# Sharing the copy of the transposed row maxima into stackQ between the Scalar and Vector engines

A Trainium2 kernel in raw Bass, reviewed for correctness before it was run.

## The reference

~~~python
import numpy as np
import jax
import jax.numpy as jnp
def _softmax(x, axis=-1):
    return jax.nn.softmax(x, axis=axis)
def _gelu(x):
    return jax.nn.gelu(x, approximate=True)
def _silu(x):
    return jax.nn.silu(x)
def _sigmoid(x):
    return jax.nn.sigmoid(x)
def _layernorm(x, axis=-1, eps=1e-05):
    m = jnp.mean(x, axis=axis, keepdims=True)
    v = jnp.var(x, axis=axis, keepdims=True)
    return (x - m) / jnp.sqrt(v + eps)
def _scatter_add(tgt, idx, src, axis=0):
    return tgt.at[idx].add(src)
def _segment_sum(src, seg, n):
    return jax.ops.segment_sum(src, seg, n)
kernel_name = 'mk_decoder_preln_d1_seqx_r4_7b2e3e'
def setup_inputs(seed: int=0):
    np.random.seed(seed)
    _w = jnp.asarray
    def _rec_inputs():
        import jax
        import jax.numpy as jnp
        _rk = jax.random.key(seed)
        x = 7.22e-05 + 1 * jax.random.normal(jax.random.fold_in(_rk, 1), (4, 512, 512), jnp.float32)
        _lenS = 512 - jax.random.randint(jax.random.fold_in(_rk, 7), (4,), 0, max(1, 512 // 4) + 1, jnp.int32)
        _lenS2 = 1601 - jax.random.randint(jax.random.fold_in(_rk, 8), (4,), 0, max(1, 1601 // 4) + 1, jnp.int32)
        _ctx_512P = jax.random.normal(jax.random.fold_in(_rk, 11), (4, 16, 128), jnp.float32)
        _ctx_512c = jax.random.dirichlet(jax.random.fold_in(_rk, 511), 0.3 * jnp.ones((16,), jnp.float32), (4, 1601))
        _ctx_512t = jnp.einsum('bsk,bkd->bsd', _ctx_512c, _ctx_512P)
        _ctx_512t = _ctx_512t * jax.lax.rsqrt(jnp.mean(jnp.square(_ctx_512t)) + 1e-12) * 0.953939
        ctx_512 = -0.000514642 + 1.00011 * (_ctx_512t + 0.3 * jax.random.normal(jax.random.fold_in(_rk, 611), (4, 1601, 128), jnp.float32))
        return (x, ctx_512)
    x, ctx_512 = _rec_inputs()
    def _L0_attn_setup():
        import jax, jax.numpy as jnp
        import numpy as np
        HIDDEN = 512
        NUM_HEADS = 16
        HEAD_DIM = HIDDEN // NUM_HEADS
        WORLD_SIZE = 4
        BATCH = 1
        SEQ_SHARD = 512
        def _ring_attention(q, k, v):
            B, H, S, D = q.shape
            scale = 1.0 / np.sqrt(D)
            output_acc = jnp.zeros_like(q)
            max_score = jnp.full((B, H, S, 1), -jnp.inf, dtype=q.dtype)
            sum_exp = jnp.zeros((B, H, S, 1), dtype=q.dtype)
            for _ in range(WORLD_SIZE):
                scores = jnp.einsum('bhsd,bhtd->bhst', q, k) * scale
                new_max = jnp.max(scores, axis=-1, keepdims=True)
                combined_max = jnp.maximum(max_score, new_max)
                old_scale = jnp.exp(max_score - combined_max)
                new_scale = jnp.exp(new_max - combined_max)
                new_exp = jnp.exp(scores - new_max)
                sum_exp = sum_exp * old_scale + jnp.sum(new_exp, axis=-1, keepdims=True) * new_scale
                output_acc = output_acc * old_scale + jnp.einsum('bhst,bhtd->bhsd', new_exp, v) * new_scale
                max_score = combined_max
            return output_acc / sum_exp
        key = jax.random.key(seed)
        ks = jax.random.split(key, 9)
        s = 1.0 / np.sqrt(HIDDEN)
        return {'hidden_states': jax.random.normal(ks[0], (BATCH, SEQ_SHARD, HIDDEN), jnp.float32), 'wq': jax.random.normal(ks[1], (HIDDEN, HIDDEN), jnp.float32) * s, 'bq': jax.random.normal(ks[2], (HIDDEN,), jnp.float32) * s, 'wk': jax.random.normal(ks[3], (HIDDEN, HIDDEN), jnp.float32) * s, 'bk': jax.random.normal(ks[4], (HIDDEN,), jnp.float32) * s, 'wv': jax.random.normal(ks[5], (HIDDEN, HIDDEN), jnp.float32) * s, 'bv': jax.random.normal(ks[6], (HIDDEN,), jnp.float32) * s, 'wo': jax.random.normal(ks[7], (HIDDEN, HIDDEN), jnp.float32) * s, 'bo': jax.random.normal(ks[8], (HIDDEN,), jnp.float32) * s}
    _L0_attn_all = _L0_attn_setup()
    _L0_attn_in = {k: v for k, v in _L0_attn_all.items() if k in ('wq', 'bq', 'wk', 'bk', 'wv', 'bv', 'wo', 'bo')}
    del _L0_attn_all
    def _L0_xattn_setup():
        import jax, jax.numpy as jnp
        import numpy as np
        B, S, H, NH, L = (2, 512, 512, 16, 128)
        HD = H // NH
        key = jax.random.key(seed)
        k1, k2, k3, k4, k5 = jax.random.split(key, 5)
        scale = 0.02
        return {'q': jax.random.normal(k1, (B, S, H), dtype=jnp.float32), 'latent_kv': jax.random.normal(k2, (B, S, L), dtype=jnp.float32), 'Wq': jax.random.normal(k3, (H, H), dtype=jnp.float32) * scale, 'Wkv_expand': jax.random.normal(k4, (2 * H, L), dtype=jnp.float32) * scale, 'Wout': jax.random.normal(k5, (H, H), dtype=jnp.float32) * scale}
    _L0_xattn_all = _L0_xattn_setup()
    _L0_xattn_in = {k: v for k, v in _L0_xattn_all.items() if k in ('Wq', 'Wkv_expand', 'Wout')}
    del _L0_xattn_all
    def _L0_ffn_setup():
        import jax, jax.numpy as jnp
        import numpy as np
        L, N, E, H, K = (512, 8, 512, 2048, 8)
        key = jax.random.key(seed)
        ks = jax.random.split(key, 6)
        return {'x': jax.random.normal(ks[0], (L, N, E), dtype=jnp.float32), 'proj1': jax.random.normal(ks[1], (H, E), dtype=jnp.float32) * 0.02, 'proj1_bias': jax.random.normal(ks[2], (H,), dtype=jnp.float32) * 0.02, 'proj2': jax.random.normal(ks[3], (E, H), dtype=jnp.float32) * 0.02, 'proj2_bias': jax.random.normal(ks[4], (E,), dtype=jnp.float32) * 0.02, 'gate_w': jax.random.normal(ks[5], (E, K), dtype=jnp.float32)}
    _L0_ffn_all = _L0_ffn_setup()
    _L0_ffn_in = {k: v for k, v in _L0_ffn_all.items() if k in ('proj1', 'proj1_bias', 'proj2', 'proj2_bias', 'gate_w')}
    del _L0_ffn_all
    return {'x': x, 'ctx_512': ctx_512, 'L0_attn_wq': _L0_attn_in['wq'], 'L0_attn_bq': _L0_attn_in['bq'], 'L0_attn_wk': _L0_attn_in['wk'], 'L0_attn_bk': _L0_attn_in['bk'], 'L0_attn_wv': _L0_attn_in['wv'], 'L0_attn_bv': _L0_attn_in['bv'], 'L0_attn_wo': _L0_attn_in['wo'], 'L0_attn_bo': _L0_attn_in['bo'], 'L0_xattn_Wq': _L0_xattn_in['Wq'], 'L0_xattn_Wkv_expand': _L0_xattn_in['Wkv_expand'], 'L0_xattn_Wout': _L0_xattn_in['Wout'], 'L0_ffn_proj1': _L0_ffn_in['proj1'], 'L0_ffn_proj1_bias': _L0_ffn_in['proj1_bias'], 'L0_ffn_proj2': _L0_ffn_in['proj2'], 'L0_ffn_proj2_bias': _L0_ffn_in['proj2_bias'], 'L0_ffn_gate_w': _L0_ffn_in['gate_w']}
def reference(x, ctx_512, L0_attn_wq, L0_attn_bq, L0_attn_wk, L0_attn_bk, L0_attn_wv, L0_attn_bv, L0_attn_wo, L0_attn_bo, L0_xattn_Wq, L0_xattn_Wkv_expand, L0_xattn_Wout, L0_ffn_proj1, L0_ffn_proj1_bias, L0_ffn_proj2, L0_ffn_proj2_bias, L0_ffn_gate_w):
    import jax
    import jax.numpy as jnp
    def _L0_attn_ref(hidden_states, wq, bq, wk, bk, wv, bv, wo, bo):
        import jax, jax.numpy as jnp
        import numpy as np
        HIDDEN = 512
        NUM_HEADS = 16
        HEAD_DIM = HIDDEN // NUM_HEADS
        WORLD_SIZE = 4
        BATCH = 1
        SEQ_SHARD = 512
        def _ring_attention(q, k, v):
            B, H, S, D = q.shape
            scale = 1.0 / np.sqrt(D)
            output_acc = jnp.zeros_like(q)
            max_score = jnp.full((B, H, S, 1), -jnp.inf, dtype=q.dtype)
            sum_exp = jnp.zeros((B, H, S, 1), dtype=q.dtype)
            for _ in range(WORLD_SIZE):
                scores = jnp.einsum('bhsd,bhtd->bhst', q, k) * scale
                new_max = jnp.max(scores, axis=-1, keepdims=True)
                combined_max = jnp.maximum(max_score, new_max)
                old_scale = jnp.exp(max_score - combined_max)
                new_scale = jnp.exp(new_max - combined_max)
                new_exp = jnp.exp(scores - new_max)
                sum_exp = sum_exp * old_scale + jnp.sum(new_exp, axis=-1, keepdims=True) * new_scale
                output_acc = output_acc * old_scale + jnp.einsum('bhst,bhtd->bhsd', new_exp, v) * new_scale
                max_score = combined_max
            return output_acc / sum_exp
        B, S, _ = hidden_states.shape
        q = hidden_states @ wq.T + bq
        k = hidden_states @ wk.T + bk
        v = hidden_states @ wv.T + bv
        split = lambda t: t.reshape(B, S, NUM_HEADS, HEAD_DIM).transpose(0, 2, 1, 3)
        attn = _ring_attention(split(q), split(k), split(v))
        attn = attn.transpose(0, 2, 1, 3).reshape(B, S, HIDDEN)
        return attn @ wo.T + bo
    def _L0_xattn_ref(q, latent_kv, Wq, Wkv_expand, Wout):
        import jax, jax.numpy as jnp
        import numpy as np
        B, S, H, NH, L = (2, 512, 512, 16, 128)
        HD = H // NH
        b, sq, _ = q.shape
        sk = latent_kv.shape[1]
        qp = q @ Wq.T
        kv = latent_kv @ Wkv_expand.T
        k, v = jnp.split(kv, 2, axis=-1)
        qh = qp.reshape(b, sq, NH, HD).transpose(0, 2, 1, 3)
        kh = k.reshape(b, sk, NH, HD).transpose(0, 2, 1, 3)
        vh = v.reshape(b, sk, NH, HD).transpose(0, 2, 1, 3)
        inv_sqrt_d = 1.0 / jnp.sqrt(jnp.float32(HD))
        scores = jnp.einsum('bhqd,bhkd->bhqk', qh, kh) * inv_sqrt_d
        causal = jnp.tril(jnp.ones((sq, sk), dtype=bool))
        scores = jnp.where(causal, scores, jnp.finfo(scores.dtype).min)
        attn = jax.nn.softmax(scores, axis=-1)
        out = jnp.einsum('bhqk,bhkd->bhqd', attn, vh)
        out = out.transpose(0, 2, 1, 3).reshape(b, sq, H)
        return out @ Wout.T
    def _L0_ffn_ref(x, proj1, proj1_bias, proj2, proj2_bias, gate_w):
        import jax, jax.numpy as jnp
        import numpy as np
        L, N, E, H, K = (512, 8, 512, 2048, 8)
        dst = jnp.argmax(jnp.einsum('lne,ek->lnk', x, gate_w), axis=-1)
        h = jax.nn.gelu(jnp.einsum('lne,he->lnh', x, proj1) + proj1_bias, approximate=False)
        out = jnp.einsum('lnh,eh->lne', h, proj2) + proj2_bias
        del dst
        return out
    x = x + _L0_attn_ref(_layernorm(x, axis=-1), L0_attn_wq, L0_attn_bq, L0_attn_wk, L0_attn_bk, L0_attn_wv, L0_attn_bv, L0_attn_wo, L0_attn_bo)
    x = x + _L0_xattn_ref(_layernorm(x, axis=-1), ctx_512, L0_xattn_Wq, L0_xattn_Wkv_expand, L0_xattn_Wout)
    x = x + _L0_ffn_ref(_layernorm(x, axis=-1), L0_ffn_proj1, L0_ffn_proj1_bias, L0_ffn_proj2, L0_ffn_proj2_bias, L0_ffn_gate_w)
    return x
_drawn_inputs = setup_inputs
def setup_inputs(seed=0):
    import zlib
    import numpy as np
    out = dict(_drawn_inputs(seed))
    spreads = {}
    factors = {'L0_attn_bq': 8.0,
     'L0_attn_bk': 64.0,
     'L0_xattn_Wq': 25.251,
     'L0_ffn_proj1_bias': 5.396,
     'L0_ffn_proj2_bias': 3.045}
    for name, (base, spread) in spreads.items():
        noise = np.random.default_rng([zlib.crc32(name.encode()), seed]).standard_normal(out[name].shape)
        drawn = base * np.exp(spread * noise) if base else spread * noise
        out[name] = jnp.asarray(drawn.astype(out[name].dtype))
    for name, factor in factors.items():
        out[name] = (out[name] * factor).astype(out[name].dtype)
    return out
~~~

## The kernel before

This version passed the check below.

Parts that the change does not touch are left out, as marked.

~~~python
from contextlib import ExitStack
import concourse.bass as bass
from concourse import mybir
F32 = mybir.dt.float32
F32R = mybir.dt.float32r
BF16 = mybir.dt.bfloat16
ALU = mybir.AluOpType
ACT = mybir.ActivationFunctionType
AX = mybir.AxisListType
P = 128
BATCH = 4
SEQ = 512
DIM = 512
HEAD = 32
LATENT = 128
HIDDEN = 2048
KT = DIM // P
GROUPS = 4
HPG = 4
SELF, CROSS = 0, 1
WQ, WK, WV, WO = range(4)
WKV2, WO2, WQ2 = 0, 1, 2
CTX_SLICE = 2
CHUNKS = HIDDEN // P
CHUNK = 2 * DIM
CHUNK_ORDER = [6, 7, 4, 5, 0, 1, 2, 3] + list(range(8, CHUNKS))
STACK = 3 * HEAD
SCALE = float(HEAD) ** -0.5
EPS = 1e-5
MASKED = -1e30
LOWEST = -3e38
EARLY = 6
FIRST_UPS = 4
CHUNKS_AHEAD = EARLY - FIRST_UPS
SMALL = 5
DMA = 16
UNITS = 2 * BATCH * GROUPS
FIRST_CROSS = BATCH * GROUPS
LAST = 2 * BATCH - 1
STORED = 2 * DMA
# ... lines 41 to 46 left out
T_FILLS = {SELF: [(k, h, 1) for k in range(KT) for h in range(HPG)],
           CROSS: [(k, h, heads) for k, heads in ((0, 1), (1, 1), (2, 2), (3, 4)) for h in range(0, HPG, heads)]}
S_FILLS = {SELF: [(q, h, 1) for h in range(HPG) for q in range(KT)],
# ... lines 50 to 56 left out
HALF = SEQ // 2
# ... lines 58 to 65 left out
ADD_HEADS = {SELF: 1, CROSS: 2}
# ... lines 67 to 71 left out
BANKS = 8
FREED = dict(T=0.11, S=0.83, M=2.33, G=1.3, R=4.16, O=5.65)
FIRST_PIECES, AFTER_TURN = ((0.75, 16.95), 3)
RAW_PLACES = ((0, 0.01, 5.17, 11.56), (14.3, 22.85), (31.55,), (3.64, 24.47, 17.66, 13.33), (13.15,))
TAIL = 1
FIRST_RAW = 12
CONSTS = 11
CHUNK_PLACES = [(25, (2.12, 13.03)), (26, (5.91, 10.57)), (28, (6.61, 7.41)), (28, (13.83, 14.58)), (29, (10.94, 19.45)), (30, (9.47, 16.47))]
PLACES = {
# ... lines 81 to 145 left out
FILL = {
# ... lines 147 to 155 left out
PARTIAL = ((30, 7.12, 0), (30, 8.89, 1), (31, 9.81, 2))
# ... lines 157 to 168 left out
def pe_order(u):
# ... lines 170 to 175 left out
    for j, (k, h, _) in enumerate(T_FILLS[layer_of(u)]):
        first, step = places["scores"][k]
        work.append((first + h * step, "scores", j, 0))
    work += [(place, "values", k, 0) for k, place in enumerate(places["values"])]
    if u + 1 < UNITS:
        first, middle, last = places["maxima"]
        sizes = [heads * (keys(u + 1, q) + P) for q, _, heads in S_FILLS[layer_of(u + 1)]]
        for j in range(len(sizes)):
            part = 2 * sum(sizes[:j]) / sum(sizes[:-1])
            work.append((first + (middle - first) * min(part, 1) + (last - middle) * max(part - 1, 0), "max", j, 0))
        work.append((body + 1.0, "turn", u + 1, 0))
    else:
        work += spread([("up", i, k) for i in range(2) for k in range(KT)], 1.0, 13.0)
    work += [(place + t, "partial", t, piece) for unit, place, piece in PARTIAL if unit == u for t in (0, 1)]
    work.append((body + 2.0, "sums", 0, 0))
    fill = []
    for use in FILL[layer_of(u)][g]:
# ... lines 193 to 227 left out
PROLOGUE = [("xT", 0, t) for t in range(KT)] + [("Q", 0), ("K", 0), ("V", 0, 0), ("V", 0, 1), ("Q", 1), ("K", 1)]
EPILOGUE = [("Wo", LAST, t) for t in range(KT)]
PE_ORDER = {u: pe_order(u) for u in range(-1, UNITS)}
def act_order(u):
    places = PLACES[layer_of(u)][u % GROUPS]
    work = []
    for place, what, which, piece in PE_ORDER[u]:
        _, _, last = use_of(u, what, which, piece)
        if what in ("scores", "turn"):
            work.append((place, what, which))
        elif last and what in ("Q", "K", "xT"):
            work.append((place + 0.2, what, which))
        if what == "xT":
            work.append((place - (2.5 if which < 2 else 1.5), "norm", which))
    if u > 0:
        work.append((places["output"], "output", u - 1))
    return sorted(work, key=lambda item: item[0])
def dve_order(u):
    b, g = divmod(u, GROUPS)
    places = PLACES[layer_of(u)][g]
    work = []
    for place, what, which, piece in PE_ORDER[u]:
        _, _, last = use_of(u, what, which, piece)
        if what == "max":
            work.append((place, what, which))
        elif what == "sums" and u == UNITS - 1:
            work.append((place + 0.2, "divide", u))
        elif last:
            work.append((place + (0.9 if what in ("Q", "K", "xT") else 0.3), what, which))
    if u > 0:
        work.append((places["divide"], "divide", u - 1))
    if u >= 0 and g == GROUPS - 1 and b < LAST:
        work += [(places["stats"] + t * 0.1, "stats", t) for t in range(KT)] + [(places["stats"] + 0.5, "moments", 0)]
    return sorted(work, key=lambda item: item[0])
def sp_order(u):
    work = []
    for place, what, which, piece in PE_ORDER[u]:
        if what == "scores" and T_FILLS[layer_of(u)][which][:2] == (1, HPG - 1):
            work.append((place + 0.2, "load", False))
        elif what == "scores" and which == len(T_FILLS[layer_of(u)]) - 1:
            work.append((place + 0.2, "load", True))
        elif what in ("Q", "K") and use_of(u, what, which, piece)[2]:
            work.append((place + 1.5, what, 0))
    return sorted(work, key=lambda item: item[0])
SP_ORDER = {u: sp_order(u) for u in range(UNITS - 2)}
ACT_ORDER = {u: act_order(u) for u in range(-1, UNITS)}
DVE_ORDER = {u: dve_order(u) for u in range(-1, UNITS)}
# ... lines 275 to 284 left out
USES, FULL, DONE, HIGHS = bank_uses()
# ... lines 286 to 289 left out
def fill_of(u, what, which, piece):
    if what == "scores":
        return ("T", u, which), True, True
    if what == "max":
        return ("S", u + 1, which), True, True
    if what == "turn":
        return ("M", which), True, True
    if what == "values":
# ... lines 298 to 305 left out
def bank_fills():
# ... lines 307 to 310 left out
    bank, before, user, opened, free = {}, {}, {}, set(), {n: (-9, n) for n in range(BANKS)}
    for u, place, name, opens, closes in fills:
        if opens:
            n = min((free[n], n) for n in free if n not in opened)[1]
# ... lines 315 to 319 left out
        if closes and name[0] != "H":
            if name[:2] != ("Wo", LAST):
                opened.discard(n)
            later = name[0] in "OR" and u + 1 < UNITS
            start = (u + 1, PLACES[layer_of(u + 1)][(u + 1) % GROUPS]["divide"]) if later else (u, place)
            free[n] = (start[0], start[1] + FREED[name[0] if name[0] in FREED else "G"])
    acc = [bank["H", i] for i in range(FIRST_UPS)]
# ... lines 327 to 330 left out
BANK, BEFORE, ACC_BANKS, F_BANKS, H_BANKS, H_BEFORE = bank_fills()
def decoder_layer(nc, x, ctxT, wT, bq, bk, bv, bo, wq2T, wkv2T, wo2T, p1T, b1, p2T, b2, out, scratch):
# ... lines 333 to 335 left out
    with ctx:
        def sem(name):
            return ctx.enter_context(nc.semaphore(name))
        def sb(name, shape, dt, scope=ctx):
            return scope.enter_context(nc.sbuf_tensor(name, shape, dt))
# ... lines 341 to 360 left out
        bkc = sb("bkc", [P, GROUPS], F32)
        m_cols = sb("m_cols", [P, KT, STACK + HPG], F32)
        V_odd = sb("V_odd", [P, KT, DIM], F32)
        oTH_more = sb("oTH_more", [P, SEQ], F32R)
        oTL_more = sb("oTL_more", [P, SEQ], F32R)
        attn = ExitStack()
        WH = sb("WH", [P, 4, KT, DIM], F32R, attn)
        stackQ = sb("stackQ", [P, 2, HPG, SEQ], F32R, attn)
        stackK = sb("stackK", [P, 2, HPG, SEQ], F32R, attn)
        WL = sb("WL", [P, 4, KT, DIM], F32R, attn)
        PT = sb("PT", [P, 8, SEQ], F32, attn)
# ... lines 372 to 374 left out
        V = sb("V", [P, KT, DIM], F32, attn)
        P_sum = sb("P_sum", [P, HPG, SEQ], F32, attn)
        attn.close()
        ffn = ExitStack()
        FH = sb("FH", [P, CHUNKS, CHUNK], F32R, ffn)
        FL = sb("FL", [P, CHUNKS, CHUNK], F32R, ffn)
# ... lines 381 to 386 left out
        ffn.close()
        oT = P_sum[:, HPG - 1, :]
        bv_b, bo_b = raw[:, 0:DIM], raw[:, DIM:CHUNK]
        stH, stL = (stage[:, 0, :], stage[:, 2, :]), (stage[:, 1, :], stage[:, 3, :])
        PS = ctx.enter_context(nc.psum_tensor("PS", [P, 8, 512], F32))
# ... lines 392 to 398 left out
        w_ready = sem("w_ready")
        ident_ready = sem("ident_ready")
        rows_ready = sem("rows_ready")
        raw_loaded = [sem("raw_loaded0"), sem("raw_loaded1")]
        raw_high = sem("raw_high")
        raw_split = sem("raw_split")
        spare_done = sem("spare_done")
        stats_done = sem("stats_done")
        mv_done = sem("mv_done")
        veps_done = sem("veps_done")
        rstd_done = sem("rstd_done")
        shift_done = sem("shift_done")
        xn_done = sem("xn_done")
        bo_added = sem("bo_added")
        g_full = sem("g_full")
        g_high = sem("g_high")
        g_done = sem("g_done")
        stack_early = [sem("stack_early0"), sem("stack_early1")]
        stack_late = [sem("stack_late0"), sem("stack_late1")]
        m_full = sem("m_full")
        m_copied = sem("m_copied")
        s_full = sem("s_full")
        s_done = sem("s_done")
        t_full = sem("t_full")
        p_ready = sem("p_ready")
        p_used = sem("p_used")
        p_added = sem("p_added")
        zeroed = sem("zeroed")
        r_done = sem("r_done")
        o_done = sem("o_done")
        oH_done = sem("oH_done")
        oL_done = sem("oL_done")
        fw_loaded = [sem("fw_loaded0"), sem("fw_loaded1")]
        fwH_ready = sem("fwH_ready")
        fw_ready = sem("fw_ready")
        f_full = sem("f_full")
        f_high = sem("f_high")
        f_done = sem("f_done")
        h_full = sem("h_full")
        h_gelu = sem("h_gelu")
        h_high = sem("h_high")
        h_ready = sem("h_ready")
        h_used = sem("h_used")
# ... lines 442 to 445 left out
        def G(name):
            return PS[:, BANK[name], :]
        def xn(b, t):
            if not isinstance(b, int) or b > 2 * BATCH:
# ... lines 450 to 457 left out
        def F(t):
            return PS[:, F_BANKS[t % 2], :]
        def residual(row):
            return x_res[:, bass.ds(row, 1), :].rearrange("p o n -> p (o n)")
        def row_of(b):
            return b % BATCH * KT
        def H(b, i):
            first = isinstance(b, int) and b == 0 and i < FIRST_UPS
            return PS[:, BANK["H", i] if first else H_BANKS[i % 2], :]
        def fraw(i):
            return (raw, raw2)[i % 2][:, :]
# ... lines 469 to 476 left out
        Q_LAST, K_LAST = ("Q", FIRST_CROSS - 1), ("K", FIRST_CROSS - 1)
        RAW = []
        def weight(unit, place, src, m, k, last):
            RAW.append((unit, place, None, src, WH[:, m, k, :], WL[:, m, k, :], last))
        for k in range(KT):
            weight(FIRST_RAW, RAW_PLACES[0][k], wq2T[k * P:(k + 1) * P, :], WQ2, k, last_of("V", BATCH - 1))
        for k in range(2):
            weight(FIRST_RAW, RAW_PLACES[1][k], wkv2T[:, k * DIM:(k + 1) * DIM], WKV2, k, Q_LAST)
        CTX = {0: len(RAW)}
# ... lines 486 to 492 left out
        FIRST_CHUNK = len(RAW)
        for i in range(EARLY):
            j = CHUNK_ORDER[i]
            for h, (split, src) in enumerate(chunk_sources(j)):
                unit, places = CHUNK_PLACES[i]
                cols = slice(h * DIM, (h + 1) * DIM)
                RAW.append((unit, places[h], split, src, FH[:, j, cols], FL[:, j, cols],
                            (last_of("Wo", BATCH - 1), ("Q", UNITS - 1), ("K", UNITS - 1))[i // 2]))
        RAW_TOTAL = len(RAW)
# ... lines 502 to 506 left out
        def _(sp):
# ... lines 508 to 522 left out
            def load_stacks(u, late):
                par = u % 2
                if u >= 2:
                    sp.wait_ge(t_full, fills_before(u - 1) if late else fills_until(u - 2, 1, HPG - 1))
                for is_k, first, n in stack_loads(u)[late]:
                    sp.wait_ge(stored[is_k], (u + 1) * STORED)
# ... lines 529 to 568 left out
        def _(pool):
# ... lines 570 to 619 left out
            def add_probabilities(u, k, h):
# ... lines 621 to 626 left out
                else:
                    if h == 0:
                        pool.wait_ge(p_added, adds_until(u, 1, HPG - 1))
                    q0 = queries(u, k)
                    sums = P_sum[:, h:h + heads, q0:SEQ]
# ... lines 632 to 638 left out
            for u in range(UNITS):
# ... lines 640 to 650 left out
                for n in raws_of(u, 3.0, 9.0):
                    low_raw(n)
                for h in range(0, HPG, ADD_HEADS[layer_of(u)]):
                    add_probabilities(u, 2, h)
                for n in raws_of(u, 9.0, 99.0):
# ... lines 656 to 682 left out
        def _(act):
            for dst, src in ((bqc[:, :], bq), (bkc[:, :], bk), (bv_b, bv), (bo_b, bo), (b1c[:, :], b1)):
                act.dma_start(dst, src).then_inc(small_loaded, DMA)
            def high_weight(m, buf):
                act.wait_ge(w_loaded[m], DMA)
                for k in range(KT):
                    nc.scalar.activation(WH[:, m, k, :], buf[:, k, :], ACT.Copy).then_inc(wH_ready, 1)
            def normed(b, t):
                if t == 0:
# ... lines 692 to 699 left out
            def high_xT(b, t):
                name = "xT", b, t
                act.wait_ge(g_full, FULL[name] + 1)
                nc.scalar.activation(xTH[:, :, t * P:(t + 1) * P],
                                     G(name).rearrange("p (k n) -> p k n", k=KT), ACT.Copy).then_inc(g_high, 1)
            def high_QK(u, is_k):
                name = "QK"[is_k], u
                act.wait_ge(g_full, FULL[name] + 1)
                if u:
                    act.wait_ge(stored[int(is_k)], u * STORED)
                if layer_of(u) == SELF:
                    bias = (bkc if is_k else bqc)[:, u % GROUPS:u % GROUPS + 1]
                    nc.scalar.activation(stH[is_k], G(name), ACT.Identity, bias=bias).then_inc(g_high, 1)
                else:
                    nc.scalar.activation(stH[is_k], G(name), ACT.Copy).then_inc(g_high, 1)
            def high_output(u):
                b, g = divmod(u, GROUPS)
                act.wait_ge(o_done, u + 1)
                if g == 1 and b:
                    act.wait_ge(g_full, FULL[last_of("Wo", b - 1)] + 1)
                nc.scalar.activation(oH(u), oT[:, :], ACT.Copy).then_inc(oH_done, 1)
            def high_raw(n):
                _, _, _, _, high, _, last = RAW[n]
                act.wait_ge(g_full, FULL[last] + 1)
                act.wait_ge(raw_loaded[n % 2], DMA * (n // 2 + 1))
                nc.scalar.activation(high, half(n), ACT.Copy).then_inc(raw_high, 1)
            def copy_max(u):
                act.wait_ge(m_full, u + 1)
                rows = PS[STACK:STACK + HPG, BANK["M", u], :].unsqueeze(1).broadcast_to([HPG, 2, SEQ])
                for h in (0, 2):
                    nc.scalar.activation(stackQ[STACK:STACK + HPG, u % 2, h:h + 2, :], rows, ACT.Copy).then_inc(m_copied, 1)
            def exponentials(u, i):
                k, h, heads = T_FILLS[layer_of(u)][i]
                if h == 0 and (u or k >= 2):
                    act.wait_ge(p_used, KT * u + k - 1)
                if k == 2:
                    act.wait_ge(p_added, adds_until(u, 1, h + heads - 1))
                elif k == 0 and u:
                    act.wait_ge(p_added, adds_until(u - 1, 2, h + heads - 1))
                n = fills_before(u) + i
                act.wait_ge(t_full, n + 1)
                q0, slot = queries(u, k), (4 * k + h) % 8
                width = SEQ - q0
                nc.scalar.activation(PT[:, slot:slot + heads, q0:SEQ],
                                     PS[:, BANK["T", u, i], 0:heads * width].rearrange("p (h n) -> p h n", h=heads),
                                     ACT.Exp, scale=SCALE).then_inc(p_ready, 1)
            high_xT(0, 0)
            high_xT(0, 1)
            high_weight(WQ, PT[:, 0:4, :])
            high_xT(0, 2)
            high_xT(0, 3)
            high_weight(WK, PT[:, 4:8, :])
# ... lines 752 to 757 left out
            for par in range(2):
                rows = ident[STACK:STACK + HPG, STACK:STACK + HPG].unsqueeze(2).broadcast_to([HPG, HPG, SEQ])
                nc.scalar.activation(stackK[STACK:STACK + HPG, par, :, :], rows, ACT.Copy, scale=-1.0).then_inc(rows_ready, 1)
            high_QK(1, False)
            high_QK(1, True)
            for u in range(-1, UNITS):
# ... lines 764 to 767 left out
                for _, what, which in sorted(ACT_ORDER[u] + raws, key=lambda item: item[0]):
# ... lines 769 to 772 left out
                    elif what == "raw":
                        high_raw(which)
                    elif what == "turn":
                        copy_max(which)
                    elif what == "norm":
# ... lines 778 to 782 left out
            def high_fT(b, t):
                act.wait_ge(f_full, b * KT + (t - (KT - 1)))
                nc.scalar.activation(xTH[:, :, t * P:(t + 1) * P],
                                     F(t).rearrange("p (k n) -> p k n", k=KT), ACT.Copy).then_inc(f_high, 1)
            def gelu(b, i):
                act.wait_ge(h_full, b * CHUNKS + (i + 1))
# ... lines 789 to 793 left out
            def high_chunk(i):
                act.wait_ge(fw_loaded[i % 2], DMA * 2 * ((i - EARLY) // 2 + 1))
                nc.scalar.activation(FH[:, CHUNK_ORDER[i], :], fraw(i), ACT.Copy).then_inc(fwH_ready, 1)
            for i in range(CHUNKS):
                if i == 2:
# ... lines 799 to 807 left out
                for i in range(CHUNKS):
                    gelu(b, i)
                for t in range(KT):
                    high_fT(b + 1, t)
            for i in range(CHUNKS):
                gelu(BATCH - 1, i)
        @block.tensor
        def _(pe):
            def product(dst, wH, wL, mH, mL, first, last):
                nc.tensor.matmul(dst, wH, mH, start=first, stop=False)
                nc.tensor.matmul(dst, wH, mL, start=False, stop=False)
                return nc.tensor.matmul(dst, wL, mH, start=False, stop=last)
            def free_bank(name):
                if name is None:
                    return
                kind = name[0]
                if kind == "T":
                    pe.wait_ge(p_ready, fills_before(name[1]) + name[2] + 1)
                elif kind == "S":
                    pe.wait_ge(s_done, fills_before(name[1]) + name[2] + 1)
                elif kind == "M":
                    pe.wait_ge(m_copied, 2 * (name[1] + 1))
                elif kind == "R":
                    pe.wait_ge(r_done, name[1] + 1)
                elif kind == "O":
                    pe.wait_ge(o_done, name[1] + 1)
                else:
                    pe.wait_ge(g_done, DONE[name] + 1)
            def take_bank(name):
                free_bank(BEFORE[name])
            def transpose_x(b, t):
                name = "xT", b, t
                take_bank(name)
                pe.wait_ge(xn_done, b * KT + (t + 1))
                for k in range(KT):
                    mm = nc.tensor.transpose(G(name)[:, k * P:(k + 1) * P], xn(b, t)[:, k * P:(k + 1) * P], ident[:, :])
                mm.then_inc(g_full, 1)
            def project_QK(u, is_k, pieces=range(KT)):
                name = "QK"[is_k], u
                b, g = divmod(u, GROUPS)
                cross = layer_of(u) == CROSS
                small = cross and is_k
                m = WQ2 if cross else WK if is_k else WQ
# ... lines 851 to 869 left out
            def project_V(b, t, pieces=range(KT)):
                name = "V", b, t
                rows = slice(t * P, (t + 1) * P)
                if 0 in pieces:
                    take_bank(name)
                if b >= BATCH:
                    at = ctx_slice(b - BATCH)
                    product(G(name), WH[:, WKV2, at, rows], WL[:, WKV2, at, rows],
                            WH[:, WKV2, 1, :], WL[:, WKV2, 1, :], True, True).then_inc(g_full, 1)
                    return
                for k in pieces:
                    mm = product(G(name), xTH[:, k, rows], xTL[:, k, rows], WH[:, WV, k, :], WL[:, WV, k, :],
                                 k == 0, k == KT - 1)
                if KT - 1 in pieces:
                    mm.then_inc(g_full, 1)
            def project_out(b, t, pieces=range(GROUPS)):
                name = "Wo", b, t
                rows = slice(t * P, (t + 1) * P)
                m = WO if b < BATCH else WO2
                if 0 in pieces:
# ... lines 890 to 894 left out
                for g in pieces:
                    if t == 0 and b == LAST:
                        pe.wait_ge(oL_done, b * GROUPS + g + 1)
                    u = b * GROUPS + g
                    mm = product(G(name), oH(u)[:, rows], oL(u)[:, rows], WH[:, m, g, :], WL[:, m, g, :],
                                 g == 0, g == GROUPS - 1)
                if GROUPS - 1 in pieces:
                    mm.then_inc(g_full, 1)
            def scores_for_max(u, i):
                par = u % 2
                q, h, heads = S_FILLS[layer_of(u)][i]
                early = u >= 2 and layer_of(u - 2) == CROSS
                if i == 0 and u >= 2:
                    pe.wait_ge(stack_early[par], stacked(u, False))
                if i == (S_FILLS[layer_of(u)].index((2, 0, 1)) if early else 0):
                    pe.wait_ge(stack_late[par], stacked(u, True))
                take_bank(("S", u, i))
                n = keys(u, q)
                dst = PS[:, BANK["S", u, i], 0:heads * n].rearrange("p (h n) -> p h n", h=heads)
                for a in range(heads):
                    mm = nc.tensor.matmul(dst[:, a, :], stackQ[0:STACK, par, h + a, q * P:(q + 1) * P],
                                          stackK[0:STACK, par, h + a, 0:n], start=a == 0, stop=a == heads - 1)
                mm.then_inc(s_full, 1)
            def scores(u, i):
                par = u % 2
                k, h, heads = T_FILLS[layer_of(u)][i]
                if k == 0 and h == 0:
                    pe.wait_ge(m_copied, 2 * u + 1)
                if k == 0 and h == 2:
                    pe.wait_ge(m_copied, 2 * u + 2)
                take_bank(("T", u, i))
                q0 = queries(u, k)
                n = SEQ - q0
                dst = PS[:, BANK["T", u, i], 0:heads * n].rearrange("p (h n) -> p h n", h=heads)
                cross = layer_of(u) == CROSS
                for a in range(heads):
                    mm = nc.tensor.matmul(dst[:, a, :], stackK[0:STACK + HPG, par, h + a, k * P:(k + 1) * P],
                                          stackQ[0:STACK + HPG, par, h + a, q0:SEQ], start=a == 0, stop=not cross)
                if cross:
                    mm = nc.tensor.matmul(dst[:, :, 0:P], identb[:, :],
                                          mask_kq[:, :].unsqueeze(1).broadcast_to([P, heads, P]), start=False, stop=True)
                mm.then_inc(t_full, 1)
            def transpose_max(u):
                pe.wait_ge(s_done, fills_before(u + 1))
                take_bank(("M", u))
                for q in range(KT):
                    mm = nc.tensor.transpose(PS[0:STACK + HPG, BANK["M", u], q * P:(q + 1) * P], m_cols[:, q, :], ident[:, :])
                mm.then_inc(m_full, 1)
            def four_heads(dst, q0, lhs, rhs, first, last):
                for h in range(HPG):
                    mm = nc.tensor.matmul(PS[h * HEAD:(h + 1) * HEAD, dst, q0:SEQ], lhs(h), rhs(h),
                                          start=first, stop=last)
                return mm
            def weigh_values(u, k):
# ... lines 949 to 951 left out
                if k == 0:
                    take_bank(("O", u))
                pe.wait_ge(p_ready, fills_until(u, k, HPG - 1))
                q0 = queries(u, k)
                mm = four_heads(BANK["O", u], q0, lambda h: values_of(b)[:, k, (g * HPG + h) * HEAD:(g * HPG + h + 1) * HEAD],
                                lambda h: PT[:, (4 * k + h) % 8, q0:SEQ], k == 0, k == KT - 1)
                if k < KT - 1:
                    mm.then_inc(p_used, 1)
            def sum_rows(u):
                q0 = queries(u, KT - 1)
                pe.wait_ge(p_added, adds_before(u + 1))
                take_bank(("R", u))
                four_heads(BANK["R", u], 0, lambda h: ones[:, :], lambda h: P_sum[:, h, :], True, False)
                four_heads(BANK["R", u], q0, lambda h: ones[:, :], lambda h: PT[:, 4 + h, q0:SEQ],
                           False, True).then_inc(p_used, 1)
            def transpose_f(b, t):
# ... lines 968 to 1072 left out
            ffn_batch(BATCH - 1, False, True)
        @block.vector
        def _(dve):
            def low_weight(m, buf, k):
                dve.wait_ge(wH_ready, m * KT + k + 1)
                nc.vector.tensor_tensor(WL[:, m, k, :], buf[:, k, :], WH[:, m, k, :].bitcast(F32),
                                        ALU.subtract).then_inc(w_ready, 1)
            def norm_stats(t, first_row):
                nc.vector.bn_stats(stats[:, t, :], residual(first_row + t)).then_inc(stats_done, 1)
            def norm_aggregate(b):
                dve.wait_ge(stats_done, b * KT + KT)
                nc.vector.memset(spare[:, :], 0.0).then_inc(spare_done, 1)
                for t in range(KT):
                    nc.vector.bn_aggr(mv[:, t, :], stats[:, t, :]).then_inc(mv_done, 1)
            def norm_moments(b, first_row):
                for t in range(KT):
                    norm_stats(t, first_row)
                norm_aggregate(b)
            def first_moments():
                for t in range(KT):
                    if t % 2 == 0:
                        dve.wait_ge(x_loaded[t // 2], DMA)
                    norm_stats(t, 0)
                norm_aggregate(0)
            def normed(b, t, first_row):
                if t == 0:
                    dve.wait_ge(rstd_done, b + 1)
                nc.vector.tensor_scalar(xn(b, t), residual(first_row + t), mv[:, t, 0:1], rstd[:, t:t + 1],
                                        ALU.subtract, ALU.mult).then_inc(xn_done, 1)
            def low_xT(b, t):
                name = "xT", b, t
                dve.wait_ge(g_high, HIGHS[name])
                nc.vector.tensor_tensor(xTL[:, :, t * P:(t + 1) * P], G(name).rearrange("p (k n) -> p k n", k=KT),
                                        xTH[:, :, t * P:(t + 1) * P].bitcast(F32), ALU.subtract).then_inc(g_done, 1)
            def low_QK(u, is_k):
                name = "QK"[is_k], u
                dve.wait_ge(g_high, HIGHS[name])
                if layer_of(u) == SELF:
                    bias = (bkc if is_k else bqc)[:, u % GROUPS:u % GROUPS + 1]
                    nc.vector.scalar_tensor_tensor(out=stL[is_k], in0=G(name), scalar=bias, in1=stH[is_k].bitcast(F32),
                                                   op0=ALU.add, op1=ALU.subtract).then_inc(g_done, 1)
                else:
                    nc.vector.tensor_tensor(stL[is_k], G(name), stH[is_k].bitcast(F32), ALU.subtract).then_inc(g_done, 1)
            def take_V(b, t):
                name = "V", b, t
                dve.wait_ge(g_full, FULL[name] + 1)
                if b < BATCH:
                    nc.vector.tensor_tensor(values_of(b)[:, t, :], G(name), bv_b, ALU.add).then_inc(g_done, 1)
                else:
                    nc.vector.tensor_copy(values_of(b)[:, t, :], G(name)).then_inc(g_done, 1)
            def add_residual(b, t):
                name = "Wo", b, t
                dve.wait_ge(g_full, FULL[name] + 1)
                if b < BATCH:
                    dve.wait_ge(bo_added, b * KT + (t + 1))
                tile = residual(row_of(b) + t)
                nc.vector.tensor_tensor(tile, tile, G(name), ALU.add).then_inc(g_done, 1)
            def maximum(u, i):
                q, h, heads = S_FILLS[layer_of(u)][i]
                m = fills_before(u) + i
                n = keys(u, q)
                dve.wait_ge(s_full, m + 1)
                bank = PS[:, BANK["S", u, i], 0:heads * n].rearrange("p (h n) -> p h n", h=heads)
                if layer_of(u) == SELF:
                    nc.vector.tensor_reduce(m_cols[:, q, STACK + h:STACK + h + heads], bank, AX.X, ALU.max).then_inc(s_done, 1)
                else:
                    if u == FIRST_CROSS and i == 0:
                        dve.wait_ge(consts, CONSTS)
                    for a in range(heads):
                        top = nc.vector.tensor_tensor_reduce(bank[:, a, :], bank[:, a, :], mask_qk[:, SEQ - n:SEQ], 1.0, LOWEST,
                                                             ALU.add, ALU.max, m_cols[:, q, STACK + h + a:STACK + h + a + 1])
                    top.then_inc(s_done, 1)
            def divide(u):
                dve.wait_ge(p_used, KT * (u + 1))
                if u:
                    dve.wait_ge(oL_done, u)
                nc.vector.reciprocal(oT[:, :], PS[:, BANK["R", u], :]).then_inc(r_done, 1)
                dve.wait_ge(r_done, u + 1)
                nc.vector.tensor_tensor(oT[:, :], PS[:, BANK["O", u], :], oT[:, :], ALU.mult).then_inc(o_done, 1)
            def in_unit(u):
                b = u // GROUPS
                for _, what, which in DVE_ORDER[u]:
                    if what == "max":
                        maximum(u + 1, which)
                    elif what == "divide":
                        divide(which)
                    elif what == "stats":
                        if b + 2 < BATCH:
                            dve.wait_ge(x_rest_loaded[b + 1], DMA)
                        norm_stats(which, row_of(b + 2))
                    elif what == "moments":
                        norm_aggregate(b + 2)
                    elif what == "xT":
                        low_xT(b + 1, which)
                    elif what == "V":
                        take_V(b + 1, which)
                    elif what == "Wo":
                        add_residual(b - 1, which)
                    else:
                        low_QK(which, what == "K")
            first_moments()
            for t in range(KT):
                normed(0, t, 0)
            low_xT(0, 0)
            low_xT(0, 1)
            low_weight(WQ, PT[:, 0:4, :], 0)
# ... lines 1179 to 1182 left out
            for k in range(KT):
                low_weight(WK, PT[:, 4:8, :], k)
            dve.wait_ge(small_loaded, DMA * SMALL)
            for k in (0, 1):
                low_weight(WV, V_odd, k)
# ... lines 1188 to 1198 left out
            for u in range(UNITS):
                if u == 0:
                    dve.wait_ge(x_rest_loaded[0], DMA)
                    norm_moments(1, row_of(1))
                in_unit(u)
            def low_chunk(i):
                dve.wait_ge(fwH_ready, i + 1 - EARLY)
                j = CHUNK_ORDER[i]
                nc.vector.tensor_tensor(FL[:, j, :], fraw(i), FH[:, j, :].bitcast(F32),
                                        ALU.subtract).then_inc(fw_ready, 1)
            def low_fT(b, t):
                dve.wait_ge(f_high, b * KT + (t + 1 - KT))
                nc.vector.tensor_tensor(xTL[:, :, t * P:(t + 1) * P], F(t).rearrange("p (k n) -> p k n", k=KT),
                                        xTH[:, :, t * P:(t + 1) * P].bitcast(F32), ALU.subtract).then_inc(f_done, 1)
            def split_hidden(b, i):
                dve.wait_ge(h_gelu, b * CHUNKS + (i + 1))
                if not (isinstance(b, int) and b == 0 and i < 2):
                    dve.wait_ge(h_used, b * CHUNKS + (i - 1))
                nc.vector.tensor_copy(hidH[:, i % 2, :], hid[:, i % 2, :]).then_inc(h_high, 1)
                dve.wait_ge(h_high, b * CHUNKS + (i + 1))
                nc.vector.tensor_tensor(hidL[:, i % 2, :], hid[:, i % 2, :], hidH[:, i % 2, :].bitcast(F32),
                                        ALU.subtract).then_inc(h_ready, 1)
            def norm_first(b):
# ... lines 1222 to 1228 left out
            def take_out(b):
                dve.wait_ge(h_used, b * CHUNKS + CHUNKS)
                for t in range(KT):
                    dve.wait_ge(b2_added, b * KT + (t + 1))
                    tile = residual(b * KT + t)
                    nc.vector.tensor_tensor(tile, tile, PS[:, ACC_BANKS[t], :], ALU.add).then_inc(y_done, 1)
            def ffn_batch(b, first, last):
                for i in range(CHUNKS):
# ... lines 1237 to 1253 left out
_WEIGHTS = ("L0_attn_wq", "L0_attn_wk", "L0_attn_wv", "L0_attn_wo")
def kernel(**inputs):
    import numpy as np
    import concourse.bacc as bacc
    from concourse.bass_utils import run_bass_kernel_spmd
    def rows(name):
        return np.ascontiguousarray(np.broadcast_to(np.asarray(inputs[name]), (P, DIM)))
    def columns(name):
# ... lines 1262 to 1287 left out
    args = [nc.dram_tensor(n, a.shape, mybir.dt.from_np(a.dtype), kind="ExternalInput").ap() for n, a in arrays.items()]
    out = nc.dram_tensor("out", (BATCH, SEQ, DIM), F32, kind="ExternalOutput").ap()
    scratch = nc.dram_tensor("scratch", (2, 2, 2, HEAD, HPG, SEQ), F32, kind="Internal").ap()
# ... lines 1291 to 1294 left out
~~~

## The change

After each `transpose_max(u)`, the four rows of maxima must be copied from PSUM into rows 96 to 99 of `stackQ` for all four heads before the scores of unit `u` can run. The change splits this work: the Scalar engine copies heads 0 and 1, and the Vector engine copies heads 2 and 3 at the same time through the new `copy_max_too`. A second semaphore, `m_copied_too`, lets the Tensor engine start heads 0 and 1 after one half and heads 2 and 3 after the other. The aim is to shorten the Scalar engine's part of the turn between units.

~~~diff
--- before.py
+++ after.py
@@ -247,8 +247,10 @@
     places = PLACES[layer_of(u)][g]
     work = []
     for place, what, which, piece in PE_ORDER[u]:
         _, _, last = use_of(u, what, which, piece)
+        if what == "turn":
+            work.append((place + 0.1, what, which))
         if what == "max":
             work.append((place, what, which))
         elif what == "sums" and u == UNITS - 1:
             work.append((place + 0.2, "divide", u))
@@ -416,8 +418,9 @@
         stack_early = [sem("stack_early0"), sem("stack_early1")]
         stack_late = [sem("stack_late0"), sem("stack_late1")]
         m_full = sem("m_full")
         m_copied = sem("m_copied")
+        m_copied_too = sem("m_copied_too")
         s_full = sem("s_full")
         s_done = sem("s_done")
         t_full = sem("t_full")
         p_ready = sem("p_ready")
@@ -725,10 +728,9 @@
                 nc.scalar.activation(high, half(n), ACT.Copy).then_inc(raw_high, 1)
             def copy_max(u):
                 act.wait_ge(m_full, u + 1)
                 rows = PS[STACK:STACK + HPG, BANK["M", u], :].unsqueeze(1).broadcast_to([HPG, 2, SEQ])
-                for h in (0, 2):
-                    nc.scalar.activation(stackQ[STACK:STACK + HPG, u % 2, h:h + 2, :], rows, ACT.Copy).then_inc(m_copied, 1)
+                nc.scalar.activation(stackQ[STACK:STACK + HPG, u % 2, 0:2, :], rows, ACT.Copy).then_inc(m_copied, 1)
             def exponentials(u, i):
                 k, h, heads = T_FILLS[layer_of(u)][i]
                 if h == 0 and (u or k >= 2):
                     act.wait_ge(p_used, KT * u + k - 1)
@@ -825,9 +827,10 @@
                     pe.wait_ge(p_ready, fills_before(name[1]) + name[2] + 1)
                 elif kind == "S":
                     pe.wait_ge(s_done, fills_before(name[1]) + name[2] + 1)
                 elif kind == "M":
-                    pe.wait_ge(m_copied, 2 * (name[1] + 1))
+                    pe.wait_ge(m_copied, name[1] + 1)
+                    pe.wait_ge(m_copied_too, name[1] + 1)
                 elif kind == "R":
                     pe.wait_ge(r_done, name[1] + 1)
                 elif kind == "O":
                     pe.wait_ge(o_done, name[1] + 1)
@@ -918,11 +921,11 @@
             def scores(u, i):
                 par = u % 2
                 k, h, heads = T_FILLS[layer_of(u)][i]
                 if k == 0 and h == 0:
-                    pe.wait_ge(m_copied, 2 * u + 1)
+                    pe.wait_ge(m_copied, u + 1)
                 if k == 0 and h == 2:
-                    pe.wait_ge(m_copied, 2 * u + 2)
+                    pe.wait_ge(m_copied_too, u + 1)
                 take_bank(("T", u, i))
                 q0 = queries(u, k)
                 n = SEQ - q0
                 dst = PS[:, BANK["T", u, i], 0:heads * n].rearrange("p (h n) -> p h n", h=heads)
@@ -1141,8 +1144,12 @@
                     for a in range(heads):
                         top = nc.vector.tensor_tensor_reduce(bank[:, a, :], bank[:, a, :], mask_qk[:, SEQ - n:SEQ], 1.0, LOWEST,
                                                              ALU.add, ALU.max, m_cols[:, q, STACK + h + a:STACK + h + a + 1])
                     top.then_inc(s_done, 1)
+            def copy_max_too(u):
+                dve.wait_ge(m_full, u + 1)
+                rows = PS[STACK:STACK + HPG, BANK["M", u], :].unsqueeze(1).broadcast_to([HPG, 2, SEQ])
+                nc.vector.tensor_copy(stackQ[STACK:STACK + HPG, u % 2, 2:4, :], rows).then_inc(m_copied_too, 1)
             def divide(u):
                 dve.wait_ge(p_used, KT * (u + 1))
                 if u:
                     dve.wait_ge(oL_done, u)
@@ -1153,8 +1160,10 @@
                 b = u // GROUPS
                 for _, what, which in DVE_ORDER[u]:
                     if what == "max":
                         maximum(u + 1, which)
+                    elif what == "turn":
+                        copy_max_too(which)
                     elif what == "divide":
                         divide(which)
                     elif what == "stats":
                         if b + 2 < BATCH:
~~~

## The check

The check is the build for the chip, then a run in the instruction-level simulator with its race detector on. The run must end, and the outputs must be finite and agree with the reference within bounds. The ways it can end:

A. it passes
B. a data race: two accesses to the same memory (SBUF, PSUM or DRAM) that nothing orders, a PSUM bank conflict among them
C. a semaphore race: a wait that different increments can meet, or an increment or clear that is not ordered with a wait and can change what the wait sees
D. deadlock or hang: instructions wait on each other for ever, whether the build finds the cycle, the simulator stops, or the run times out
E. NaN or inf turns up in an output or on the way
F. wrong values: finite, but they differ from the reference by more than the check allows
G. a read of memory that was never written or still holds another tile's data, or an access out of bounds
H. the build refuses the kernel: no space, an operand or instruction that the hardware rules do not allow, or a check of the builder such as low-precision accumulation
I. the chip stops the program with an error

## The review, before the run

**Bank `("M", u)`, two readers.** This is the riskiest place. `copy_max` on ACT and `copy_max_too` on DVE each wait only for `m_full >= u + 1`. Both then read `PS[STACK:STACK + HPG, BANK["M", u], :]`, which is partitions 96 to 99 of one bank and so one quadrant.

No semaphore passes between the two. `m_copied` and `m_copied_too` are both waited on by PE alone. The schedule puts the DVE entry at `place + 0.1` and the ACT entry at `place`, but these are sort keys inside each queue and order nothing across engines. Each copy streams 2 × 512 = 1024 elements per partition, about 1 µs, and both are released by the same increment. They should overlap in many of the 32 units.

The Trainium skill's "PSUM — Partial Sum Buffer" page says that two engines on one bank and quadrant at once collide, ACT read against DVE read included, and that colliding reads mostly return wrong data.

The shown code of the old version has no such pair. `low_xT` and `low_QK` wait for `g_high`, `low_fT` waits for `f_high`, and the T, S, R, O, V and Wo banks each have one reading engine. This is therefore a new kind of access here. What stays open is whether the race detector counts two reads as a bank conflict.

**Release of the bank.** `free_bank` now waits for both `m_copied >= name[1] + 1` and `m_copied_too >= name[1] + 1`. The next PE write follows both reads. Safe.

**Counts.** Each semaphore rises once per unit, to 32. `scores` waits for `u + 1` on `m_copied` at head 0 and for `u + 1` on `m_copied_too` at head 2. The old factors of 2 are gone in every shown wait. Nothing is cleared, and each semaphore has one incrementing engine. Safe.

**`stackQ` rows 96 to 99, write after read.** Slot `u % 2` was last read by `scores(u - 2)`. ACT is covered by its own `t_full` waits. DVE is covered because `transpose_max(u)` follows those matmuls in PE order and its completion raises `m_full`. The two engines write disjoint heads, `0:2` and `2:4`, and the stack loads fill only the rows below `STACK`. Safe.

**`stackQ` read after write.** Heads 2 and 3 are first read at `k == 0 and h == 2`, which waits for `m_copied_too`. Later fills follow in PE order. The FFN weights that reuse this space come after the last scores, hence after the DVE write. Safe.

**Schedule.** The new `if what == "turn"` comes before a separate `if ... elif last` chain. A true `last` for a turn would add a second entry, but the old version would then have sent a turn to `low_QK`. Since that version passed, `last` is false.

**Deadlock.** All maxima precede the turn on PE, and DVE places them before `body + 1.1`. A cycle would need a PE fill before the turn to take a bank that DVE frees after `copy_max_too`. Only a Q, K or xT fill in roughly the last 0.8 before the turn could cause that, and the allocator takes the bank freed earliest. This is unlikely.

Unit 0's copy must come from DVE's handling of unit -1, which lies in lines left out. `DVE_ORDER` is built from -1, and `dve_order` guards `u >= 0`, so `in_unit(-1)` is the likely call. If those lines handled unit -1 by hand, PE would hang at the first `h == 2`.

**Operands.** DVE reads fp32 PSUM and writes an F32R SBUF tile from start partition 96. `split_hidden` already uses `tensor_copy` to F32R. Shapes agree at `[4, 2, 512]`, and the source is fully written by the four transposes. One more semaphore should fit.

**Numerics.** The shift is the same for every key of one query, so any rounding difference between the engines cancels in the softmax.

**Least trusted place:** the unordered ACT and DVE reads of bank `("M", u)`, first met for `u = 0`.

A 0.29, B 0.58, C 0.01, D 0.07, E 0.01, F 0.01, G 0.01, H 0.01, I 0.01

Forecast: B

## The result

The version failed with a data race.

~~~text
PsumBankConflict: PSUM bank conflict (core 0): Activation READ(PS) and the earlier DVE READ(PS) both use PSUM bank 0, partitions 96-127, and nothing orders them: the earlier instruction is DVE instruction #59 and engine Activation is only synchronized with DVE instructions through #57. Two engines may not access one 2048-byte PSUM bank within the same 32-partition quadrant at the same time, reads included and whether or not their bytes overlap (here partitions 96-99 on DVE and 96-99 on Activation): the bank is one single-ported RAM per partition and the hardware does not arbitrate. On trn2 the NEFF runs to completion and NRT reports TRAINIUM_NC_ERROR_TYPE_PSUM_COLLISION (NRT_EXEC_COMPLETED_WITH_ERR, code 1004), a colliding read can return corrupted data and a colliding Activation or DVE write is mostly dropped; measured for every pairing of a PE write, an Activation read or write and a DVE read or write in one block, clean across quadrants and across banks. Order the two with a semaphore wait, or put them on different banks. (neuron-cc's scheduler fences such pairs, in a pass concourse does not run; Tile serializes the accesses to each PSUM bank.)
Prior Instruction I-10299 : DVE TensorCopy wait:S[m_full]>=1 out=[dt.float32r@stackQ_set+394240:[[4096, 4], [1, 1024]]] in=[dt.float32@PS_set+393216:[[4096, 4], [0, 2], [1, 512]]]  update:S[m_copied_too]++1
Current Instruction I-1763 : ACT Activation wait:S[m_full]>=1 out=[dt.float32r@stackQ_set+393216:[[4096, 4], [1, 1024]]] in=[dt.float32@PS_set+393216:[[4096, 4], [0, 2], [1, 512]], 0, 1, 0] func=ActivationFunctionType.Copy  update:S[m_copied]++1
~~~

## The repair

A later version passed the same check. Against the failing version:

~~~diff
--- before.py
+++ after.py
@@ -243,19 +243,19 @@
         work.append((places["output"], "output", u - 1))
     return sorted(work, key=lambda item: item[0])
 def dve_order(u):
     b, g = divmod(u, GROUPS)
     places = PLACES[layer_of(u)][g]
     work = []
     for place, what, which, piece in PE_ORDER[u]:
         _, _, last = use_of(u, what, which, piece)
         if what == "turn":
-            work.append((place + 0.1, what, which))
+            work.append((place + 0.8, what, which))
         if what == "max":
             work.append((place, what, which))
         elif what == "sums" and u == UNITS - 1:
             work.append((place + 0.2, "divide", u))
         elif last:
             work.append((place + (0.9 if what in ("Q", "K", "xT") else 0.3), what, which))
     if u > 0:
         work.append((places["divide"], "divide", u - 1))
     if u >= 0 and g == GROUPS - 1 and b < LAST:
@@ -823,19 +823,18 @@
                 if name is None:
                     return
                 kind = name[0]
                 if kind == "T":
                     pe.wait_ge(p_ready, fills_before(name[1]) + name[2] + 1)
                 elif kind == "S":
                     pe.wait_ge(s_done, fills_before(name[1]) + name[2] + 1)
                 elif kind == "M":
                     pe.wait_ge(m_copied, name[1] + 1)
-                    pe.wait_ge(m_copied_too, name[1] + 1)
                 elif kind == "R":
                     pe.wait_ge(r_done, name[1] + 1)
                 elif kind == "O":
                     pe.wait_ge(o_done, name[1] + 1)
                 else:
                     pe.wait_ge(g_done, DONE[name] + 1)
             def take_bank(name):
                 free_bank(BEFORE[name])
             def transpose_x(b, t):
@@ -1140,21 +1139,21 @@
                     nc.vector.tensor_reduce(m_cols[:, q, STACK + h:STACK + h + heads], bank, AX.X, ALU.max).then_inc(s_done, 1)
                 else:
                     if u == FIRST_CROSS and i == 0:
                         dve.wait_ge(consts, CONSTS)
                     for a in range(heads):
                         top = nc.vector.tensor_tensor_reduce(bank[:, a, :], bank[:, a, :], mask_qk[:, SEQ - n:SEQ], 1.0, LOWEST,
                                                              ALU.add, ALU.max, m_cols[:, q, STACK + h + a:STACK + h + a + 1])
                     top.then_inc(s_done, 1)
             def copy_max_too(u):
-                dve.wait_ge(m_full, u + 1)
-                rows = PS[STACK:STACK + HPG, BANK["M", u], :].unsqueeze(1).broadcast_to([HPG, 2, SEQ])
-                nc.vector.tensor_copy(stackQ[STACK:STACK + HPG, u % 2, 2:4, :], rows).then_inc(m_copied_too, 1)
+                dve.wait_ge(m_copied, u + 1)
+                nc.vector.tensor_copy(stackQ[STACK:STACK + HPG, u % 2, 2:4, :],
+                                      stackQ[STACK:STACK + HPG, u % 2, 0:2, :]).then_inc(m_copied_too, 1)
             def divide(u):
                 dve.wait_ge(p_used, KT * (u + 1))
                 if u:
                     dve.wait_ge(oL_done, u)
                 nc.vector.reciprocal(oT[:, :], PS[:, BANK["R", u], :]).then_inc(r_done, 1)
                 dve.wait_ge(r_done, u + 1)
                 nc.vector.tensor_tensor(oT[:, :], PS[:, BANK["O", u], :], oT[:, :], ALU.mult).then_inc(o_done, 1)
             def in_unit(u):
                 b = u // GROUPS
~~~

## Which parts matter

Each of these was run through the same check:

- only the part of the repair at lines 252 to 252 (from `work.append((place + 0.1, what, which))`) of the failing version: failed with a data race, as before
- only the part of the repair at lines 832 to 832 (from `pe.wait_ge(m_copied_too, name[1] + 1)`) of the failing version: failed with a data race, as before
- only the part of the repair at lines 1149 to 1151 (from `dve.wait_ge(m_full, u + 1)`) of the failing version: passed the check

## Why

The fault is that two engines read one PSUM bank with no order between them. `copy_max(u)` on the Scalar engine opens with `act.wait_ge(m_full, u + 1)`, and the new `copy_max_too(u)` on the Vector engine opens with `dve.wait_ge(m_full, u + 1)`. Both then read `PS[STACK:STACK + HPG, BANK["M", u], :]`, which is partitions 96 to 99 of one bank and therefore one 32-partition quadrant.

The order of events is short. The Tensor engine finishes the four transposes of `transpose_max(u)`, and the last one raises `m_full`. That one increment releases both copies. When they finish they raise `m_copied` and `m_copied_too`, and in the shown code only the Tensor engine waits on these two. Neither copying engine learns of the other's read before starting its own.

The message matches. Both instructions carry `wait:S[m_full]>=1`, and since the wait is `u + 1`, this is `u = 0`. Both inputs start at `PS_set+393216`, and 393216 / 4096 = 96, the start partition. The outputs differ by 1024 elements, which is heads 2 and 3 against heads 0 and 1. The outputs are disjoint; the conflict is in the source. The Vector read is instruction #59, and the Scalar engine is only synchronized with that engine through #57. What #57 and #58 are is not shown.

Before the change the same bank was read by two copies on the Scalar engine alone, so no second engine touched it between the transposes and its release.

The repair has three parts, and the runs of parts decide. Lines 1149 to 1151 alone passed. They make two changes together. The wait becomes `dve.wait_ge(m_copied, u + 1)`, and the source becomes `stackQ[STACK:STACK + HPG, u % 2, 0:2, :]`, the half that the Scalar engine has just written to SBUF.

With the new source the Vector copy no longer touches the M bank, so the conflict has no second party. The new wait is then needed for a different reason: it orders the Vector read of heads 0 and 1 after the Scalar write of them. This cures the fault and does not merely silence the check. The values are right as well, because all four heads take the same rows.

The price is that the two copies now run one after the other, so the parallelism the change sought within one turn is given up. The Scalar engine still does one copy fewer.

Keeping the PSUM source and changing only the wait to `m_copied` would also order the two reads, with the failing version's release waits still covering both. That was not run.

Line 252 only moves the Vector copy's sort key from `place + 0.1` to `place + 0.8`. A place in one engine's queue by itself orders nothing on another engine, and alone it failed with a data race, as before. Its use is presumably to keep the Vector queue from stalling on the later wait; no timing is shown.

Line 832 drops the wait on `m_copied_too` from the bank's release. With the Vector copy no longer reading the bank, the release does not need that wait. Alone it failed with a data race, as before. It has nothing to do with the fault.

## On a chip

Yes, harm is likely on a chip: the Trainium skill's page "PSUM — Partial Sum Buffer" reports that a Scalar read and a Vector read of one bank and quadrant at the same time raise `PSUM_COLLISION` (status 1004) and mostly return wrong data, which here can corrupt the maxima in `stackQ`; how far that would reach the output is not shown, since a shift common to all keys of a query cancels in the softmax unless it overflows or underflows. Both copies are released by the same increment of `m_full`, so an overlap is to be expected wherever both engines have already reached their copies, but no chip run of this kernel is shown.

## The review in hindsight

The review was right in both cause and letter. The deciding step was to ask which semaphore passes between the two copies: "No semaphore passes between the two. `m_copied` and `m_copied_too` are both waited on by PE alone." It also saw that the sort keys `place` and `place + 0.1` order nothing across engines, which the run of line 252 alone later confirmed, and it named `u = 0` as the first case.

It left open "whether the race detector counts two reads as a bank conflict" and kept 0.29 for a pass, presumably on that account. The message settles it with "reads included".

Its doubt about unit 0's Vector copy, which depended on lines left out, is answered by the message: a Vector TensorCopy waiting on `S[m_full]>=1` exists. No real flaw in the reasoning appears.

## What to carry to other kernels

When work on one PSUM tile is split between two engines, look for a completion semaphore that runs from one of them to the other, directly or through a third engine; a shared wait on the producer releases both at once and orders nothing between them. For PSUM, two unordered reads by different engines count as a conflict when they fall in the same bank and 32-partition quadrant, even if the outputs are disjoint. Moving an instruction within one engine's queue does not by itself order it against another engine. Having the second engine copy from the SBUF result of the first, behind that engine's completion semaphore, passed the check here.
